# A change to a kernel

A Trainium2 kernel in raw Bass. Each change is traced through the code before it is run; then its result is given, and at the end why.

## The inputs

From the reference program:

~~~python
kernel_name = 'mk_recurrent_d4_jaxref_r8_ac92a5'
~~~

The reference program's inputs, by name, type and shape:

~~~text
L0_attn_x: float32 [2, 1024, 128]
L0_attn_g1: float32 [128]
L0_attn_b1: float32 [128]
L0_attn_Wqkv_a: float32 [128, 384]
L0_attn_bqkv_a: float32 [384]
L0_attn_Wp_a: float32 [128, 128]
L0_attn_bp_a: float32 [128]
L0_attn_Wqkv_s: float32 [128, 384]
L0_attn_bqkv_s: float32 [384]
L0_attn_Wo_s: float32 [128, 128]
L0_attn_bo_s: float32 [128]
L0_attn_Wo: float32 [128, 128]
L0_attn_bo: float32 [128]
L0_attn_gm: float32 [128]
L0_attn_bm: float32 [128]
L0_attn_W1: float32 [128, 512]
L0_attn_b1m: float32 [512]
L0_attn_W2: float32 [512, 128]
L0_attn_b2m: float32 [128]
L0_ffn_router_w: float32 [128, 8]
L0_ffn_router_b: float32 [8]
L0_ffn_w1: float32 [8, 128, 512]
L0_ffn_b1: float32 [8, 512]
L0_ffn_w2: float32 [8, 512, 128]
L0_ffn_b2: float32 [8, 128]
L1_attn_Wq: float32 [1024, 128]
L1_attn_Wk: float32 [1024, 128]
L1_attn_Wv: float32 [1024, 128]
L1_attn_Wlr: float32 [32, 128]
L1_attn_Wbeta: float32 [32, 128]
L1_attn_Wo: float32 [128, 1024]
L1_attn_W_in_init: float32 [1, 64, 16, 64]
L1_attn_W_out_init: float32 [1, 64, 16, 64]
L1_ffn_W_sw: float32 [128, 8]
L1_ffn_b_sw: float32 [8]
L1_ffn_W1: float32 [8, 128, 512]
L1_ffn_b1: float32 [8, 512]
L1_ffn_W2: float32 [8, 512, 128]
L1_ffn_b2: float32 [8, 128]
L2_attn_w_qkv: float32 [128, 384]
L2_attn_b_qkv: float32 [384]
L2_attn_w_out: float32 [128, 128]
L2_attn_b_out: float32 [128]
L2_attn_w_gate: float32 [128, 128]
L2_attn_b_gate: float32 [128]
L2_attn_pos_bias: float32 [44, 16]
L2_ffn_g1: float32 [128]
L2_ffn_g2: float32 [128]
L2_ffn_wq: float32 [128, 128]
L2_ffn_wk: float32 [128, 32]
L2_ffn_wv: float32 [128, 32]
L2_ffn_wo: float32 [128, 128]
L2_ffn_gate: float32 [128, 4]
L2_ffn_w1: float32 [4, 128, 384]
L2_ffn_w2: float32 [4, 384, 128]
L2_ffn_w3: float32 [4, 128, 384]
L3_attn_Wq: float32 [128, 128]
L3_attn_Wk: float32 [128, 128]
L3_attn_Wv: float32 [128, 128]
L3_attn_Wu: float32 [128, 128]
L3_attn_bu: float32 [128]
L3_ffn_router_W: float32 [128, 15]
L3_ffn_router_b: float32 [15]
L3_ffn_sW1: float32 [128, 128]
L3_ffn_sb1: float32 [128]
L3_ffn_sW2: float32 [128, 128]
L3_ffn_sb2: float32 [128]
L3_ffn_eW1: float32 [15, 128, 128]
L3_ffn_eb1: float32 [15, 128]
L3_ffn_eW2: float32 [15, 128, 128]
L3_ffn_eb2: float32 [15, 128]
~~~

## The kernel

This version passes the check below. Parts that the changes do not touch are left out, as marked.

~~~python
from contextlib import ExitStack
import numpy as np
import concourse.bass as bass
from concourse import mybir
F32 = mybir.dt.float32
BF16 = mybir.dt.bfloat16
ACT = mybir.ActivationFunctionType
ALU = mybir.AluOpType
AX = mybir.AxisListType
P = 128
T = 2048
SL = 512
NS = T // SL
N = 1024
class Kit:
    pass
def layer_norm(nc, tag, kit, src, dst, gain_dram=None, rms=False):
    tiles = T // P
    with nc.cleanup_on_exit(), ExitStack() as ctx:
        sb = lambda name, shape: ctx.enter_context(nc.sbuf_tensor(f"{tag}_{name}", shape, F32))
# ... lines 21 to 24 left out
        ps = [ctx.enter_context(nc.psum_tensor(f"{tag}_ps{s}", [P, SL], F32)) for s in range(NS)]
        ps_var = ctx.enter_context(nc.psum_tensor(f"{tag}_psvar", [P, tiles], F32))
        sem = lambda name: nc.alloc_semaphore(f"{tag}_{name}")
        loaded, mean_ready, centered, squared, var_ready = (sem(n) for n in ("loaded", "mean_ready", "centered", "squared", "var_ready"))
        chain, var_in, std_ready, diag_ready, spread, scaled = (sem(n) for n in (
            "chain", "var_in", "std_ready", "diag_ready", "spread", "scaled"))
# ... lines 31 to 37 left out
                def _(sp):
                    sp.dma_start(gain[:, 0:n_gain], gain_dram).then_inc(loaded, 16)
                    sp.wait_ge(loaded, 16)
            @block.tensor
            def _(pe):
                if not rms:
                    for s in range(NS):
                        pe.matmul(ps[s][:, :], kit.mean[:, :], src[:, s * SL:(s + 1) * SL], start=True, stop=True).then_inc(mean_ready, 1)
                for t in range(tiles):
                    if t % 4 == 0:
                        pe.wait_ge(squared, t // 4 + 1)
                    mm = pe.matmul(ps_var[:, t:t + 1], sq[:, t * P:(t + 1) * P], kit.mean[:, 0:1], start=True, stop=True)
                mm.then_inc(var_ready, 1)
                for s in range(NS):
                    pe.wait_ge(diag_ready, s + 1)
                    pe.matmul(ps[s][:, :], kit.ones[:, :], diag[:, 4 * s:4 * s + 4, :], start=True, stop=True).then_inc(spread, 1)
            @block.scalar
            def _(ac):
                for s in range(NS):
                    if not rms:
                        ac.wait_ge(centered, s + 1)
                    ac.activation(sq[:, s * SL:(s + 1) * SL], base[:, s * SL:(s + 1) * SL], ACT.Square).then_inc(squared, 1)
                ac.wait_ge(var_in, 1)
                ac.activation(inv[:, :], var[:, :], ACT.Sqrt).then_inc(std_ready, 1)
# ... lines 62 to 100 left out
        ps = [ctx.enter_context(nc.psum_tensor(f"{tag}_ps{s}", [P, SL], F32)) for s in range(NS)]
        sem = lambda name: nc.alloc_semaphore(f"{tag}_{name}")
# ... lines 103 to 106 left out
            def _(sp):
                sp.dma_start(w[:, :, :], w_dram).then_inc(loaded, 16)
                sp.dma_start(cols[:, :], columns_dram).then_inc(loaded, 16)
                sp.wait_ge(loaded, 32)
            @block.tensor
            def _(pe):
                pe.wait_ge(loaded, 32)
                for n, (terms, bias, act, rows, out, add) in enumerate(jobs):
                    for s in range(NS):
                        if n:
                            pe.wait_ge(emptied, (n - 1) * NS + s + 1)
                        for i, (k, src) in enumerate(terms):
                            mm = pe.matmul(ps[s][0:rows, :], w[:, k, 0:rows], ins[src](s),
                                           start=i == 0, stop=i == len(terms) - 1)
                        mm.then_inc(product_ready, 1)
            @block.scalar
            def _(ac):
                ac.wait_ge(loaded, 32)
                for n, (terms, bias, act, rows, out, add) in enumerate(jobs):
                    for s in range(NS):
                        ac.wait_ge(product_ready, n * NS + s + 1)
                        target = ps[s][0:rows, :] if add else out[:, s * SL:(s + 1) * SL]
                        if bias is None:
                            ins_ = ac.activation(target, ps[s][0:rows, :], ACT.Copy if act is None else act)
                        else:
                            ins_ = ac.activation(target, ps[s][0:rows, :], ACT.Identity if act is None else act,
                                                 bias=cols[0:rows, bias:bias + 1])
                        ins_.then_inc(added if add else emptied, 1)
            if any(j[5] for j in jobs):
                @block.vector
                def _(ve):
                    k = 0
                    for n, (terms, bias, act, rows, out, add) in enumerate(jobs):
                        if add:
                            for s in range(NS):
                                k += 1
                                ve.wait_ge(added, k)
                                part = out[:, s * SL:(s + 1) * SL]
                                ve.tensor_tensor(part, ps[s][0:rows, :], part, ALU.add).then_inc(emptied, 1)
def slices_of(a):
    return lambda s: a[:, s * SL:(s + 1) * SL]
def heads_of(out_all, g):
    return lambda s: out_all[:, (s // 2) * 4 + g, (s % 2) * SL:(s % 2 + 1) * SL]
def values(nc, tag, kit, xin, wv_dram, bias_dram, key_heads, v_all, function=None):
# ... lines 151 to 154 left out
        ps = [ctx.enter_context(nc.psum_tensor(f"{tag}_ps{i}", [P, 4, nv], F32)) for i in range(4)]
        sem = lambda name: nc.alloc_semaphore(f"{tag}_{name}")
# ... lines 157 to 159 left out
            def _(sp):
                sp.dma_start(w[:, :], wv_dram).then_inc(loaded, 16)
                sp.dma_start(bias[:, :], bias_dram.broadcast_to([P, nv])).then_inc(loaded, 16)
                sp.wait_ge(loaded, 32)
            @block.gpsimd
            def _(po):
                po.memset(v_all[:, :, :, :, 9:32], 0.0).then_inc(filled, 1)
                po.memset(v_all[:, :, :, :, 8:9], 1.0).then_inc(filled, 1)
            @block.tensor
            def _(pe):
                pe.wait_ge(loaded, 32)
                for i in range(4):
                    for k in range(4):
                        t = 4 * i + k
                        mm = pe.matmul(ps[i][:, k, :], xin[:, t * P:(t + 1) * P], w[:, :], start=True, stop=True)
                    mm.then_inc(product_ready, 1)
            @block.vector
            def _(ve):
                ve.wait_ge(loaded, 32)
                for t in range(16):
                    if t % 4 == 0:
                        ve.wait_ge(product_ready, t // 4 + 1)
                    b, kt = t // 8, t % 8
                    ve.tensor_tensor(v_all[:, b * 4:b * 4 + 4, kt, :, 0:8],
                                     ps[t // 4][:, t % 4, :].rearrange("p (g h e) -> p g h e", g=4, h=key_heads),
                                     bias[:, :].rearrange("p (g h e) -> p g h e", g=4, h=key_heads), ALU.add).then_inc(placed, 1)
def query_parts(nc, tag, kit, xin, w_dram, bias_dram, rows, slots, dest, rope_dram=None):
    nw = 2 if rope_dram is not None else 1
    with nc.cleanup_on_exit(), ExitStack() as ctx:
        sb = lambda name, shape, dt=F32: ctx.enter_context(nc.sbuf_tensor(f"{tag}_{name}", shape, dt))
# ... lines 190 to 193 left out
        part = [sb(f"part{i}", [rows, T], BF16) for i in range(3)]
        rope = [sb(f"rope{i}", [rows, N]) for i in range(2)] if nw == 2 else []
        ps = [ctx.enter_context(nc.psum_tensor(f"{tag}_ps{s}", [rows, SL], F32)) for s in range(NS * nw)]
        sem = lambda name: nc.alloc_semaphore(f"{tag}_{name}")
# ... lines 198 to 202 left out
            def _(sp):
                sp.dma_start(w[:, :], w_dram).then_inc(loaded, 16)
                if bias_dram is not None:
                    sp.dma_start(bias[:, :], bias_dram).then_inc(loaded, 16)
                for i, r in enumerate(rope):
                    sp.dma_start(r[:, :], rope_dram[i, 0:rows]).then_inc(loaded, 16)
                for i, p in enumerate(slots):
                    sp.wait_ge(split, (1, 3, 4)[p])
                    sp.dma_start(dest[:, i * E8:(i + 1) * E8, :, :].rearrange("b e h n -> (e h) b n"),
                                 part[p][:, :].rearrange("r (b n) -> r b n", b=2)).then_inc(stored, 16)
                sp.wait_ge(stored, 16 * len(slots))
            @block.tensor
            def _(pe):
                pe.wait_ge(loaded, 16 * loads)
                for k in range(nw):
                    for s in range(NS):
                        pe.matmul(ps[k * NS + s][:, :], w[:, k * rows:(k + 1) * rows], xin[:, s * SL:(s + 1) * SL],
                                  start=True, stop=True).then_inc(product_ready, 1)
            if nw == 1:
                @block.scalar
                def _(ac):
                    for s in range(NS):
                        ac.wait_ge(product_ready, s + 1)
                        if bias_dram is None:
                            ac.activation(full[:, s * SL:(s + 1) * SL], ps[s][:, :], ACT.Copy).then_inc(whole, 1)
                        else:
                            ac.activation(full[:, s * SL:(s + 1) * SL], ps[s][:, :], ACT.Identity, bias=bias[:, 0:1]).then_inc(whole, 1)
# ... lines 230 to 247 left out
def route(nc, tag, kit, xn, router_dram, bias_dram, experts, top, mode, gates, gate_dram, total, capacity=None):
    E = experts
    tiles = T // P
    with nc.cleanup_on_exit(), ExitStack() as ctx:
        sb = lambda name, shape, dt=F32: ctx.enter_context(nc.sbuf_tensor(f"{tag}_{name}", shape, dt))
# ... lines 253 to 262 left out
        sem = lambda name: nc.alloc_semaphore(f"{tag}_{name}")
        loaded, logits_ready, shifted, exp_done, chain, gates_ready, turned, gates_in, stored = (sem(n) for n in (
            "loaded", "logits_ready", "shifted", "exp_done", "chain", "gates_ready", "turned", "gates_in", "stored"))
        chosen, counted, filled = sem("chosen"), sem("counted"), sem("filled")
        with nc.Block() as block:
            @block.sync
            def _(sp):
                sp.dma_start(w[:, :], router_dram).then_inc(loaded, 16)
                sp.dma_start(bias[:, :], bias_dram.broadcast_to([P, E])).then_inc(loaded, 16)
                sp.wait_ge(gates_in, NS)
                sp.dma_start(gate_dram, gates[0:total, :]).then_inc(stored, 16)
                sp.wait_ge(stored, 16)
# ... lines 275 to 294 left out
            def _(ac):
                ac.wait_ge(shifted, 1)
                ac.activation(p[:, :, :], p[:, :, :], ACT.Exp).then_inc(exp_done, 1)
                for s in range(NS):
                    ac.wait_ge(turned, s + 1)
                    ac.activation(gates[0:total, s * SL:(s + 1) * SL], ps_t[s][:, :], ACT.Copy).then_inc(gates_in, 1)
            @block.vector
            def _(ve):
# ... lines 303 to 322 left out
                lower = kit.lower[:, :, :][:, 0:E, 0:E].unsqueeze(1).broadcast_to([P, tiles, E, E])
# ... lines 324 to 343 left out
def residual(nc, tag, x, s_out, result, plus=None, dropped_dram=None, xn=None):
    with nc.cleanup_on_exit(), ExitStack() as ctx:
        drop = ctx.enter_context(nc.sbuf_tensor(f"{tag}_drop", [P, T], F32))
        sem = lambda name: nc.alloc_semaphore(f"{tag}_{name}")
        loaded, complete, silu_done, multiplied, updated = (sem(n) for n in ("loaded", "complete", "silu_done", "multiplied", "updated"))
        masked = sem("masked")
        with nc.Block() as block:
            if dropped_dram is not None:
                @block.sync
                def _(sp):
                    sp.dma_start(drop[:, :], dropped_dram.broadcast_to([P, T])).then_inc(loaded, 16)
                    sp.wait_ge(loaded, 16)
            @block.scalar
            def _(ac):
                for s in range(NS):
                    part = slice(s * SL, (s + 1) * SL)
                    if plus is not None or dropped_dram is not None:
                        ac.wait_ge(complete, s + 1)
                    ac.activation(result[:, part], result[:, part], ACT.Silu).then_inc(silu_done, 1)
            @block.vector
            def _(ve):
                if dropped_dram is not None:
                    ve.wait_ge(loaded, 16)
                for s in range(NS):
                    part = slice(s * SL, (s + 1) * SL)
# ... lines 369 to 374 left out
                for s in range(NS):
                    part = slice(s * SL, (s + 1) * SL)
# ... lines 377 to 380 left out
def add_to(nc, tag, a, b, out):
    with nc.cleanup_on_exit():
        added = nc.alloc_semaphore(f"{tag}_added")
        with nc.Block() as block:
            @block.vector
            def _(ve):
                for s in range(NS):
                    part = slice(s * SL, (s + 1) * SL)
                    ve.tensor_tensor(out[:, part], a[:, part], b[:, part], ALU.add).then_inc(added, 1)
def linear_attention(nc, tag, kit, xin, w_dram, cols_dram, v_all, out_all):
    chunks = N // P
    with nc.cleanup_on_exit(), ExitStack() as ctx:
        sb = lambda name, shape, dt=F32: ctx.enter_context(nc.sbuf_tensor(f"{tag}_{name}", shape, dt))
# ... lines 394 to 401 left out
        rec = sb("rec", [P, SL])
# ... lines 403 to 405 left out
        ps_o = ctx.enter_context(nc.psum_tensor(f"{tag}_o", [P, 4, P], F32))
# ... lines 407 to 409 left out
        sem = lambda name: nc.alloc_semaphore(f"{tag}_{name}")
        loaded, product_ready, biased, clipped, exp_done, feature = (sem(n) for n in (
            "loaded", "product_ready", "biased", "clipped", "exp_done", "feature"))
        split_ready, a_ready, masked, turned, ktok_in, num_ready, num_in, den_ready, u_ready, chain, state_ready = (
            sem(n) for n in ("split_ready", "a_ready", "masked", "turned", "ktok_in", "num_ready", "num_in",
                             "den_ready", "u_ready", "chain", "state_ready"))
        clipped_high, updated, inverted = sem("clipped_high"), sem("updated"), sem("inverted")
        with nc.Block() as block:
            @block.sync
            def _(sp):
                sp.dma_start(w[:, :, :], w_dram).then_inc(loaded, 16)
                sp.dma_start(cols[:, :], cols_dram).then_inc(loaded, 16)
                sp.wait_ge(loaded, 32)
# ... lines 423 to 530 left out
def mixture(nc, tag, xn, gates, w1_dram, w2_dram, b2_dram, gate_dram, result, experts, chunks, act,
# ... lines 532 to 538 left out
    with nc.cleanup_on_exit(), ExitStack() as ctx:
        sb = lambda name, shape, dt=F32: ctx.enter_context(nc.sbuf_tensor(f"{tag}_{name}", shape, dt))
# ... lines 541 to 546 left out
        ps_o = [ctx.enter_context(nc.psum_tensor(f"{tag}_pso{s}", [P, SL], F32)) for s in range(NS)]
        sem = lambda name: nc.alloc_semaphore(f"{tag}_{name}")
# ... lines 549 to 560 left out
        with nc.Block() as block:
# ... lines 562 to 566 left out
            def _(sp):
                sp.dma_start(b2[:, :], b2_dram).then_inc(b2_in, 16)
                for u in range(group):
                    load(sp, u, u)
                if turns > 1:
                    with sp.Fori(0, turns - 1) as it:
                        for u in range(group):
                            sp.wait_ge(added, it * step_count + ((u + 1) * per + 1))
                            load(sp, u, it * group + (u + group))
                sp.wait_ge(b2_in, 16)
                for u in range(group):
                    sp.wait_ge(expert_in[u], 48 * turns)
# ... lines 579 to 616 left out
            if act_scale != 1.0:
                @block.gpsimd
                def _(po):
                    with po.Fori(0, turns) as it:
                        for u in range(group):
                            po.wait_ge(expert_in[u], it * 48 + 48)
                            po.sem_inc(passed, 1)
                            po.tensor_scalar(w1[u][:, F:F + chunks], w1[u][:, F:F + chunks], act_scale, None, ALU.mult).then_inc(scaled, 1)
                            po.tensor_scalar(gate[u][:, :], gate[u][:, :], 1.0 / act_scale, None, ALU.mult).then_inc(scaled, 1)
            @block.vector
            def _(ve):
                with ve.Fori(0, turns) as it:
                    for k, (u, s, c) in enumerate(steps):
# ... lines 630 to 632 left out
                        part = hidden[:, k % ring, :]
                        if gated_unit:
                            ve.tensor_tensor(part, ps_h[(k % ring) * kinds + 1][:, :], part, ALU.mult).then_inc(lifted, 1)
                            ve.wait_ge(lifted, it * step_count + (k + 1))
                        ve.tensor_tensor(part, part, gate[u][:, s * SL:(s + 1) * SL], ALU.mult).then_inc(gated, 1)
                ve.wait_ge(added, turns * step_count + 1)
                for s in range(NS):
                    ve.tensor_copy(result[:, s * SL:(s + 1) * SL], ps_o[s][:, :]).then_inc(evacuated, 1)
GH = 4
E8 = 8
# ... lines 643 to 681 left out
def attend(nc, tag, mode, scale, q_dram, k_dram, v_all, key_heads, out_all, kit, slots=4):
    groups = 8
    nparts = 1 if mode == "window" else 2
    hw = 4 if mode == "window" else 2
    width = 1024 // hw
    steps = score_steps(mode)
    uses = max_uses(mode)
# ... lines 689 to 695 stand in the diff
    plan, given = [], 0
    for k in range(nst):
        upto = min(len(uses), (len(uses) * (k + 1) + spread - 1) // spread)
        row = [("max", i) for i in range(given, upto)]
# ... lines 700 to 709 stand in the diff
    with nc.cleanup_on_exit(), ExitStack() as ctx:
        sb = lambda name, shape, dt=F32: ctx.enter_context(nc.sbuf_tensor(f"{tag}_{name}", shape, dt))
        sem = lambda name: nc.alloc_semaphore(f"{tag}_{name}")
        qst = [sb(f"qst{u}", [P, GH * N], BF16) for u in range(slots)]
        kst = [sb(f"kst{u}", [P, key_heads, N], BF16) for u in range(slots)]
        val = [sb(f"val{u}", [P, 8, key_heads, 32]) for u in range(slots)]
        prob = [sb(f"prob{r}", [P, GH, width]) for r in range(2)]
# ... lines 717 to 728 stand in the diff
        small_free = sem("small_free")
        hi_done = sem("hi_done")
        column_done = sem("column_done")
        scores_ready = sem("scores_ready")
# ... lines 733 to 739 stand in the diff
            pe.wait_ge(small_free, small_of(it, u, n - 2 if n >= 3 else 0))
            return n % 3
        def steps_of(it, u, k):
            return it * (slots * nst) + (u * nst + k)
        def exps_of(it, u, e):
            return it * (slots * nexp) + (u * nexp + e)
        def slices_of(it, u, s):
            return it * (slots * 2) + (u * 2 + s)
        with nc.Block() as block:
            def load(sp, u, b):
                sp.dma_start(qst[u][0:ROWS, :].rearrange("r (h n) -> r h n", h=GH),
                             q_dram[bass.ds(b, 1), :, GH * u:GH * u + GH, :].rearrange("b r h n -> (b r) h n")).then_inc(staged[u], 16)
                sp.dma_start(kst[u][0:ROWS, :, :],
                             k_dram[bass.ds(b, 1), :, key_heads * u:key_heads * (u + 1), :].rearrange("b r h n -> (b r) h n")).then_inc(staged[u], 16)
                sp.dma_start(val[u][:, :, :, :], v_all[:, bass.ds(b * 4 + u, 1), :, :, :].rearrange("p g t h c -> p (g t) h c")).then_inc(staged[u], 16)
            def shift(sp, u, count):
                sp.wait_ge(small_free, count)
                for part in range(2):
# ... lines 758 to 765 stand in the diff
                    for u in range(slots):
                        shift(sp, (u + 1) % slots, small_of(it, u, turn_at + 1))
                        sp.wait_ge(probs_used, steps_of(it, u, nst + 2))
                        load(sp, u, (it + 1) % 2)
# ... lines 770 to 783 stand in the diff
                    kh = h if key_heads == GH else 0
                    mm = pe.matmul(ps_s[bank][:, col:col + nk], qst[u][0:ROWS, h * N + qt * P:h * N + (qt + 1) * P],
                                   kst[u][0:ROWS, kh, k0:k0 + nk], start=True, stop=mask is None, skip_group_check=True)
                    if mask is not None:
                        mm = pe.matmul(ps_s[bank][:, col + nk - mask[1]:col + nk], kit.ident_bf[:, :],
                                       kit.mask_qk[:, mask[0]:mask[0] + mask[1]], start=False, stop=True,
                                       skip_group_check=True)
                    col += 2 * P
                return mm
# ... lines 793 to 799 stand in the diff
                        pe.wait_ge(small_free, n - 2)
                    max_matmuls(pe, 0, use, n % 3).then_inc(small_ready, 1)
                pe.wait_ge(column_done, 1)
                pe.transpose(ps_s[len(uses) % 3][0:GH * 8, 0:P], mcol[:, :], kit.ident[:, :]).then_inc(small_ready, 1)
                with pe.Fori(0, groups // slots) as it:
                    for u in range(slots):
                        nu = (u + 1) % slots
# ... lines 807 to 813 stand in the diff
                                for blk in range(blocks):
                                    if e == 0:
                                        pe.wait_ge(probs_ready, exps_of(it, u, 1))
                                    elif e >= 2:
                                        pe.wait_ge(probs_ready, exps_of(it, u, e))
                                    for jj in range(hw):
                                        j = blk * hw + jj
                                        kh = j if key_heads == GH else 0
                                        mm = pe.matmul(ps_st[e % 2][:, jj, c0:c0 + w], kst[u][:, kh, kt * P:(kt + 1) * P],
                                                       qst[u][:, j * N + s * SL + off:j * N + s * SL + off + w],
                                                       start=True, stop=mask is None, skip_group_check=True)
                                        if mask is not None:
                                            mm = pe.matmul(ps_st[e % 2][:, jj, c0:c0 + mask[1]], kit.ident_bf[:, :],
                                                           kit.mask_kq[:, mask[0]:mask[0] + mask[1]], start=False,
# ... lines 828 to 833 stand in the diff
                                first = k == 1 or steps[k - 2][0] != s
                                if first:
                                    pe.wait_ge(o_copied, slices_of(it, u, s + 1))
                                pe.wait_ge(probs_ready, exps_of(it, u, k * blocks + 1))
                                for j in range(GH):
                                    kh = j if key_heads == GH else 0
                                    mm = pe.matmul(ps_o[32 * j:32 * j + 32, off:off + w], val[u][:, kt, kh, :],
# ... lines 841 to 867 stand in the diff
                        for k, (s, kt, off, w, mask) in enumerate(steps):
                            c0 = 0 if mode == "window" else off
                            for blk in range(blocks):
                                ac.wait_ge(scores_ready, exps_of(it, u, e + 1))
                                if blk == 0 and k == 0:
# ... lines 873 to 881 left out
            def reduce_use(ve, use, bank):
                h, qt, k0, nk, mask, part = use[0]
# ... lines 884 to 889 left out
                return ve.tensor_reduce(mpart[:, i:i + 2, 0], ps_s[bank][:, :].rearrange("p (a k) -> p a k", a=2), AX.X, ALU.max)
            def split_max(ve, bank, hi_count):
                ve.tensor_scalar(mhl[:, 0, :], ps_s[bank][0:GH * 8, 0:P], -1.0, None, ALU.mult).then_inc(hi_done, 1)
                ve.wait_ge(hi_done, hi_count)
                ve.scalar_tensor_tensor(mhl[:, 1, :], ps_s[bank][0:GH * 8, 0:P], -1.0, mhl[:, 0, :], ALU.mult,
# ... lines 895 to 901 stand in the diff
                    ve.wait_ge(small_ready, n + 1)
                    reduce_use(ve, use, n % 3).then_inc(small_free, 1)
                ve.wait_ge(small_free, len(uses))
                ve.tensor_reduce(mcol[:, :], mpart[:, :, :], AX.X, ALU.max).then_inc(column_done, 1)
                ve.wait_ge(small_ready, start)
                split_max(ve, len(uses) % 3, 2)
                with ve.Fori(0, groups // slots) as it:
                    for u in range(slots):
                        for n, (what, i) in enumerate(order):
                            bank = n % 3
                            ve.wait_ge(small_ready, small_of(it, u, n + 1))
                            if what == "max":
                                reduce_use(ve, uses[i], bank).then_inc(small_free, 1)
                                if i == len(uses) - 1:
                                    ve.wait_ge(small_free, small_of(it, u, n + 1))
                                    ve.tensor_reduce(mcol[:, :], mpart[:, :, :], AX.X, ALU.max).then_inc(column_done, 1)
# ... lines 918 to 928 stand in the diff
F = 64
def fast_weights(nc, tag, xn, wqk, wv, wo, win0, wout0, woutT0, decay_in, decay_out, rate_in, rate_out, y, ident):
    with nc.cleanup_on_exit(), ExitStack() as ctx:
        sb = lambda name, shape, dt=F32: ctx.enter_context(nc.sbuf_tensor(f"{tag}_{name}", shape, dt))
        sem = lambda name: nc.alloc_semaphore(f"{tag}_{name}")
# ... lines 934 to 984 left out
        with nc.Block() as block:
# ... lines 986 to 998 left out
            def turn(pe, bank, sources):
# ... lines 1000 to 1239 left out
def dilated_attention(nc, tag, kit, xin, w_dram, cols_dram, taps_dram, y):
# ... lines 1241 to 1244 left out
    with nc.cleanup_on_exit(), ExitStack() as ctx:
        sb = lambda name, shape, dt=F32: ctx.enter_context(nc.sbuf_tensor(f"{tag}_{name}", shape, dt))
# ... lines 1247 to 1264 left out
        sem = lambda name: nc.alloc_semaphore(f"{tag}_{name}")
        loaded, padded, projected, placed = sem("loaded"), sem("padded"), sem("projected"), sem("placed")
        chain, tap_shifted, tap_exp, tap_sum, tap_ln = (sem(n) for n in ("chain", "tap_shifted", "tap_exp", "tap_sum", "tap_ln"))
        multiplied, used, scores_ready, shifted, exp_done, probs_ready = (sem(n) for n in (
            "multiplied", "used", "scores_ready", "shifted", "exp_done", "probs_ready"))
        turned, turned_in, spread, weighted, added, gate_ready, gated, out_ready, out_in = (sem(n) for n in (
# ... lines 1271 to 1275 left out
        with nc.Block() as block:
            @block.sync
            def _(sp):
                sp.dma_start(w[:, :, :], w_dram).then_inc(loaded, 16)
                sp.dma_start(cols[:, :], cols_dram).then_inc(loaded, 16)
                sp.dma_start(pb[:, :, :], taps_dram.broadcast_to([P, taps, H])).then_inc(loaded, 16)
                sp.wait_ge(loaded, 48)
# ... lines 1283 to 1369 left out
            def _(ve):
                done = [0]
                def link(ins):
                    done[0] += 1
                    ins.then_inc(chain, 1)
                    ve.wait_ge(chain, done[0])
# ... lines 1376 to 1392 left out
                for s in range(NS):
# ... lines 1394 to 1403 left out
                    ve.tensor_copy(att[:, :, n_in, :], bias[:, n_in, :].unsqueeze(1).broadcast_to([P, 4, H])).then_inc(scores_ready, 1)
# ... lines 1405 to 1415 left out
                    for i, off in enumerate(SHIFTS):
                        k = s * n_in + i
                        ve.wait_ge(spread, k + 1)
# ... lines 1419 to 1428 left out
def chunk_rates(nc, tag, kit, xin, w_dram, rate_dram, decay_dram, decay_in, decay_out, rate_in, rate_out):
    K4 = 64
    chunks = N // 64
    with nc.cleanup_on_exit(), ExitStack() as ctx:
        sb = lambda name, shape, dt=F32: ctx.enter_context(nc.sbuf_tensor(f"{tag}_{name}", shape, dt))
# ... lines 1434 to 1436 left out
        ps = [ctx.enter_context(nc.psum_tensor(f"{tag}_ps{s}", [K4, SL], F32)) for s in range(NS)]
        sem = lambda name: nc.alloc_semaphore(f"{tag}_{name}")
        loaded, ready, sigmoid_done, summed, scaled, stored, spread = (sem(n) for n in (
            "loaded", "ready", "sigmoid_done", "summed", "scaled", "stored", "spread"))
        with nc.Block() as block:
            @block.sync
            def _(sp):
# ... lines 1444 to 1453 left out
                for kind in range(2):
                    rate, decay = ((rate_in, decay_in), (rate_out, decay_out))[kind]
                    for half in range(2):
                        r = slice(64 * half, 64 * half + 64)
                        sp.dma_start(rate[r, :, :], rate_dram[kind, half:half + 1].broadcast_to([64, chunks, 16])).then_inc(spread, 16)
                        sp.dma_start(decay[r, :, :, :], decay_dram[kind, half:half + 1].broadcast_to([64, chunks, 8, 2])).then_inc(spread, 16)
                sp.wait_ge(spread, 16 * 8)
            @block.tensor
            def _(pe):
                pe.wait_ge(loaded, 16)
                for s in range(NS):
                    pe.matmul(ps[s][:, :], w[:, :], xin[:, s * SL:(s + 1) * SL], start=True, stop=True).then_inc(ready, 1)
            @block.scalar
            def _(ac):
                for s in range(NS):
                    ac.wait_ge(ready, s + 1)
                    ac.activation(sig[:, s * SL:(s + 1) * SL], ps[s][:, :], ACT.Sigmoid).then_inc(sigmoid_done, 1)
            @block.vector
            def _(ve):
                ve.wait_ge(sigmoid_done, NS)
                ve.tensor_reduce(mean[:, :, :], sig[:, :].rearrange("p (b c n) -> p b c n", b=2, c=chunks), AX.X, ALU.add).then_inc(summed, 1)
                ve.wait_ge(summed, 1)
                ve.tensor_scalar(mean[:, :, :], mean[:, :, :], kit.columns[0:K4, 2:3], None, ALU.mult).then_inc(scaled, 1)
def load_constants(nc, ctx, kit, a):
# ... lines 1478 to 1487 stand in the diff
        with nc.Block() as block:
            @block.sync
            def _(sp):
                for name, tile in loads.items():
                    sp.dma_start(tile[:], a["c_" + name]).then_inc(loaded, 16)
                sp.dma_start(masks[:, :], a["c_masks"]).then_inc(loaded, 16)
                sp.wait_ge(loaded, 16 * (len(loads) + 1))
            @block.vector
            def _(ve):
                ve.wait_ge(loaded, 16 * (len(loads) + 1))
                ve.tensor_copy(kit.ident_bf[:, :], kit.ident[:, :]).then_inc(converted, 1)
                ve.tensor_copy(kit.mask_kq[:, :], masks[:, 0:2 * P]).then_inc(converted, 1)
                ve.tensor_copy(kit.mask_qk[:, :], masks[:, 2 * P:4 * P]).then_inc(converted, 1)
def move(nc, tag, pairs):
    with nc.cleanup_on_exit():
        moved = nc.alloc_semaphore(f"{tag}_moved")
        with nc.Block() as block:
            @block.sync
            def _(sp):
                for dst, src in pairs:
                    sp.dma_start(dst, src).then_inc(moved, 16)
                sp.wait_ge(moved, 16 * len(pairs))
class Buffers:
    pass
def layer0_attention(nc, kit, a, m):
    h = m.g
    layer_norm(nc, "l0n1", kit, m.xn, h, a["l0_ln1"])
    with ExitStack() as ctx:
        v_all = ctx.enter_context(nc.sbuf_tensor("l0_v", [P, 8, 8, GH, 32], F32))
        out_all = ctx.enter_context(nc.sbuf_tensor("l0_out", [P, 8, N], F32))
        query_parts(nc, "l0q", kit, h, a["l0_wq"], a["l0_bq"], P, PARTS_Q, kit.q_dram)
# ... lines 1519 to 1524 stand in the diff
        values(nc, "l0sv", kit, h, a["l0_wsv"], a["l0_bsv"], GH, v_all)
        linear_attention(nc, "l0s", kit, h, a["l0_wsqk"], a["l0_bsqk"], v_all, out_all)
        project(nc, "l0sp", [(terms, 0, None, P, m.s, True)], outs, a["l0_wos"], a["l0_bos"])
    project(nc, "l0m", [([(0, 0)], 0, None, P, m.g, False)], [slices_of(m.s)], a["l0_wo"], a["l0_bo"])
# ... lines 1529 to 1532 left out
        one = ctx.enter_context(nc.sbuf_tensor("l0_one", [1, T], F32))
# ... lines 1534 to 1544 left out
        sb = lambda name, shape: ctx.enter_context(nc.sbuf_tensor(f"l1_{name}", shape, F32))
# ... lines 1546 to 1560 left out
def layer2_attention(nc, kit, a, m):
    with ExitStack() as ctx:
        kit.spread = ctx.enter_context(nc.sbuf_tensor("l2_spread", [P, 8, P], F32))
        move(nc, "l2c", [(kit.spread[:, :, :], a["c_spread"])])
        dilated_attention(nc, "l2", kit, m.xn, a["l2_w"], a["l2_cols"], a["l2_taps"], m.s)
def layer2_ffn(nc, kit, a, m):
    layer_norm(nc, "f2n1", kit, m.xn, m.g, a["f2_g1"], rms=True)
    with ExitStack() as ctx:
        v_all = ctx.enter_context(nc.sbuf_tensor("f2_v", [P, 8, 8, 1, 32], F32))
        out_all = ctx.enter_context(nc.sbuf_tensor("f2_out", [P, 8, N], F32))
        query_parts(nc, "f2q", kit, m.g, a["f2_wq"], None, P, PARTS_Q, kit.q_dram, a["c_rope_q"])
# ... lines 1572 to 1577 stand in the diff
    with ExitStack() as ctx:
        norm = ctx.enter_context(nc.sbuf_tensor("f2_norm", [P, T], F32))
        moe = ctx.enter_context(nc.sbuf_tensor("f2_moe", [P, T], F32))
        gates = ctx.enter_context(nc.sbuf_tensor("f2_gates", [16, T], F32))
# ... lines 1582 to 1585 left out
def layer3_attention(nc, kit, a, m):
    with ExitStack() as ctx:
        v_all = ctx.enter_context(nc.sbuf_tensor("l3_v", [P, 8, 8, GH, 32], F32))
        out_all = ctx.enter_context(nc.sbuf_tensor("l3_out", [P, 8, N], F32))
        query_parts(nc, "l3q", kit, m.xn, a["l3_wq"], None, P, PARTS_Q, kit.q_dram)
# ... lines 1591 to 1596 stand in the diff
    with ExitStack() as ctx:
        gates = ctx.enter_context(nc.sbuf_tensor("f3_gates", [16, T], F32))
        route(nc, "f3r", kit, m.xn, a["f3_router"], a["f3_router_b"], 15, 3, "plain", gates, kit.gate_dram[0:16, :], 16)
        mixture(nc, "f3", m.xn, gates, a["f3_w1"], a["f3_w2"], a["f3_b2"], kit.gate_dram, m.g, 16, 1, ACT.Relu)
# ... lines 1601 to 1604 left out
    kit, m = Kit(), Buffers()
    scratch = lambda name, shape, dt: nc.dram_tensor(name, shape, dt).ap()
    kit.q_dram = scratch("q_parts", [2, ROWS, 16, N], BF16)
    kit.k_dram = scratch("k_parts", [2, ROWS, 16, N], BF16)
    kit.k4_dram = scratch("k4_parts", [2, ROWS, 4, N], BF16)
    kit.gate_dram = scratch("gate_rows", [16, T], F32)
    kit.rate_dram = scratch("rates", [2, 2, NC, 2 * HP], F32)
    kit.decay_dram = scratch("decays", [2, 2, NC, HP, 2], F32)
# ... lines 1613 to 1623 left out
        move(nc, "y", [(out, m.x[:, :])])
def shape_constants():
    f = np.float32
    c = {}
# ... lines 1628 to 1633 stand in the diff
    col = p[None, None]
    head = 4 * np.arange(4)[None, :, None] + col // 32
    c["blocks"] = ((p[:, None, None] // E8 == head) & (col % 32 <= E8)).astype(f)
    c["head4"] = ((p[:, None] // E8) % 4 == np.arange(4)[None]).astype(f)
    c["heads"] = ((p[:, None] // E8 == np.arange(16)[None]) * f(E8 ** -0.5)).astype(f)
    scale = np.where(p < 32, 0.001 / 64, 0.9 / 64)
    c["columns"] = np.stack([np.full(P, 1e-5), np.full(P, 1.1920928955078125e-07), scale], 1).astype(f)
    lower = np.arange(16)[None, :] < np.arange(16)[:, None]
# ... lines 1642 to 1662 left out
    def by_dim(w, heads=16):
        return w.reshape(w.shape[:-1] + (heads, E8)).swapaxes(-1, -2).reshape(w.shape)
    def rotated(w, heads=16):
# ... lines 1666 to 1672 left out
        e, _, f = w.shape
        return np.concatenate([w, b.reshape(e, f // P, P).transpose(0, 2, 1)], 2)
    def experts2(w):
        e, f, _ = w.shape
# ... lines 1677 to 1743 left out
~~~

## The check

Each version is built for the chip and then run in the instruction-level simulator with its race detector on. The run must end, and the outputs must be finite and agree with the reference within bounds. A version can fail by a data race, a semaphore race, a deadlock, NaN or inf, wrong values, a read of memory that it has not written, or a refusal by the build. The simulator fills memory that was never written with NaN and refuses most reads of bytes that still belong to an earlier tile.

## Change 1, to the kernel above

~~~diff
--- before.py
+++ after.py
@@ -689,7 +689,7 @@
     blocks = GH // hw
     nst = len(steps)
     nexp = nst * blocks
-    small = len(uses) + 1 + 2
+    small = len(uses) + 1
     start = len(uses) + 1
     slice_end = [max(k for k, st in enumerate(steps) if st[0] == s) for s in range(2)]
     spread = max(1, int(nst * 0.85))
@@ -700,10 +700,7 @@
         given = upto
         if k == spread:
             row.append(("turn", 0))
-        if k == slice_end[0] + 2:
-            row.append(("den", 0))
         plan.append(row)
-    plan.append([("den", 1)])
     order = [x for row in plan for x in row]
     turn_at = order.index(("turn", 0))
     assert len(order) == small
@@ -717,12 +714,10 @@
         mpart = sb("mpart", [P, GH * 8, nparts])
         mcol = sb("mcol", [P, GH * 8])
         mhl = sb("mhl", [GH * 8, 2, P], BF16)
-        osb = sb("osb", [P, SL])
-        rec = sb("rec", [P, SL])
         ps_st = [ctx.enter_context(nc.psum_tensor(f"{tag}_st{r}", [P, hw, width], F32)) for r in range(2)]
         ps_o = ctx.enter_context(nc.psum_tensor(f"{tag}_o", [P, SL], F32))
         ps_s = [ctx.enter_context(nc.psum_tensor(f"{tag}_s{r}", [P, SL], F32)) for r in range(3)]
-        cleared = sem("cleared")
+        cleared = [sem(f"cleared{u}") for u in range(slots)]
         staged = [sem(f"staged{u}") for u in range(slots)]
         shift_in = [sem(f"shift_in{u}") for u in range(slots)]
         small_ready = sem("small_ready")
@@ -733,7 +728,6 @@
         probs_ready = sem("probs_ready")
         probs_used = sem("probs_used")
         o_copied = sem("o_copied")
-        osb_free = sem("osb_free")
         def small_of(it, u, n):
             return it * (slots * small) + (start + u * small + n)
         def small_bank(pe, it, u, n):
@@ -758,8 +752,8 @@
                     sp.dma_start(qst[u][ROWS + part:ROWS + part + 1, :], mhl[:, part, :]).then_inc(shift_in[u], 16)
             @block.sync
             def _(sp):
-                sp.wait_ge(cleared, 3 * slots)
                 for u in range(slots):
+                    sp.wait_ge(cleared[u], 3)
                     load(sp, u, 0)
                 shift(sp, 0, start)
                 with sp.Fori(0, groups // slots) as it:
@@ -770,14 +764,16 @@
                 for u in range(slots):
                     sp.wait_ge(staged[u], 48 * (groups // slots + 1))
                     sp.wait_ge(shift_in[u], 32 * (groups // slots + (u == 0)))
+            def clear(eng, u):
+                eng.memset(qst[u][:, :], 0.0).then_inc(cleared[u], 1)
+                eng.memset(kst[u][:, :, :], 0.0).then_inc(cleared[u], 1)
+                eng.wait_ge(cleared[u], 2)
+                eng.memset(kst[u][32:64, :, :], 1.0).then_inc(cleared[u], 1)
+                eng.wait_ge(cleared[u], 3)
             @block.gpsimd
             def _(po):
-                for u in range(slots):
-                    po.memset(qst[u][:, :], 0.0).then_inc(cleared, 1)
-                    po.memset(kst[u][:, :, :], 0.0).then_inc(cleared, 1)
-                po.wait_ge(cleared, 2 * slots)
-                for u in range(slots):
-                    po.memset(kst[u][32:64, :, :], 1.0).then_inc(cleared, 1)
+                for u in range(2, slots):
+                    clear(po, u)
             def max_matmuls(pe, u, use, bank):
                 col = 0
                 for h, qt, k0, nk, mask, part in use:
@@ -793,7 +789,6 @@
             @block.tensor
             def _(pe):
                 pe.sem_inc(probs_used, 2)
-                pe.wait_ge(cleared, 3 * slots)
                 pe.wait_ge(staged[0], 48)
                 for n, use in enumerate(uses):
                     if n >= 3:
@@ -807,7 +802,19 @@
                         pe.wait_ge(staged[nu], it * 48 + (96 if nu == 0 else 48))
                         pe.wait_ge(shift_in[u], it * 32 + 32)
                         e = n = 0
+                        def fill(row):
+                            nonlocal n
+                            for what, i in row:
+                                bank = small_bank(pe, it, u, n)
+                                if what == "max":
+                                    max_matmuls(pe, nu, uses[i], bank).then_inc(small_ready, 1)
+                                else:
+                                    pe.wait_ge(column_done, it * slots + (u + 2))
+                                    pe.transpose(ps_s[bank][0:GH * 8, 0:P], mcol[:, :], kit.ident[:, :]).then_inc(small_ready, 1)
+                                n += 1
                         for k in range(nst + 1):
+                            row = plan[k] if k < nst else []
+                            cuts = [len(row) * c // (blocks + 1) for c in range(blocks + 2)]
                             if k < nst:
                                 s, kt, off, w, mask = steps[k]
                                 c0 = 0 if mode == "window" else off
@@ -828,6 +835,7 @@
                                                            stop=True, skip_group_check=True)
                                     mm.then_inc(scores_ready, 1)
                                     e += 1
+                                    fill(row[cuts[blk]:cuts[blk + 1]])
                             if k >= 1:
                                 s, kt, off, w, mask = steps[k - 1]
                                 c0 = 0 if mode == "window" else off
@@ -841,27 +849,15 @@
                                                    prob[(k - 1) % 2][:, j, c0:c0 + w], start=first,
                                                    stop=k - 1 in slice_end, skip_group_check=True)
                                 mm.then_inc(probs_used, 1)
-                            for what, i in plan[k]:
-                                if what == "max":
-                                    bank = small_bank(pe, it, u, n)
-                                    max_matmuls(pe, nu, uses[i], bank).then_inc(small_ready, 1)
-                                elif what == "turn":
-                                    bank = small_bank(pe, it, u, n)
-                                    pe.wait_ge(column_done, it * slots + (u + 2))
-                                    pe.transpose(ps_s[bank][0:GH * 8, 0:P], mcol[:, :], kit.ident[:, :]).then_inc(small_ready, 1)
-                                else:
-                                    bank = small_bank(pe, it, u, n)
-                                    pe.wait_ge(o_copied, slices_of(it, u, i + 2))
-                                    pe.matmul(ps_s[bank][:, :], kit.den_sel[:, :], osb[:, :], start=True, stop=True).then_inc(small_ready, 1)
-                                n += 1
+                            fill(row[cuts[blocks]:])
             @block.scalar
             def _(ac):
                 ac.sem_inc(probs_ready, 1)
                 ac.sem_inc(o_copied, 1)
                 def copy_out(it, u, s):
                     ac.wait_ge(probs_used, steps_of(it, u, slice_end[s] + 3))
-                    ac.wait_ge(osb_free, slices_of(it, u, s + 1))
-                    ac.activation(osb[:, :], ps_o[:, :], ACT.Copy).then_inc(o_copied, 1)
+                    ac.activation(out_all[:, bass.ds(it * slots + u, 1), s * SL:(s + 1) * SL].rearrange("p g n -> p (g n)"),
+                                  ps_o[:, :], ACT.Copy).then_inc(o_copied, 1)
                 with ac.Fori(0, groups // slots) as it:
                     for u in range(slots):
                         e = 0
@@ -895,7 +891,8 @@
                                         ALU.subtract).then_inc(small_free, 1)
             @block.vector
             def _(ve):
-                ve.sem_inc(osb_free, 1)
+                clear(ve, 0)
+                clear(ve, 1)
                 ve.memset(mpart[:, :, :], -3.0e38).then_inc(hi_done, 1)
                 ve.wait_ge(hi_done, 1)
                 for n, use in enumerate(uses):
@@ -918,11 +915,53 @@
                             elif what == "turn":
                                 ve.wait_ge(shift_in[u], it * 32 + 32)
                                 split_max(ve, bank, it * slots + (u + 3))
-                            else:
-                                ve.reciprocal(rec[:, :], ps_s[bank][:, :]).then_inc(small_free, 1)
-                                ve.wait_ge(small_free, small_of(it, u, n + 1))
-                                ve.tensor_tensor(out_all[:, bass.ds(it * slots + u, 1), i * SL:(i + 1) * SL].rearrange("p g n -> p (g n)"),
-                                                 osb[:, :], rec[:, :], ALU.mult).then_inc(osb_free, 1)
+def normalise(nc, tag, kit, out_all, extra=0.0):
+    tiles = N // P
+    with nc.cleanup_on_exit(), ExitStack() as ctx:
+        rec = ctx.enter_context(nc.sbuf_tensor(f"{tag}_rec", [P, 8 * tiles, GH], F32))
+        wide = [ctx.enter_context(nc.sbuf_tensor(f"{tag}_wide{i}", [P, 4, GH, 32], F32)) for i in range(4)]
+        ps_den = ctx.enter_context(nc.psum_tensor(f"{tag}_den", [P, 8 * tiles, GH], F32))
+        ps = [ctx.enter_context(nc.psum_tensor(f"{tag}_ps{i}", [P, SL], F32)) for i in range(4)]
+        sem = lambda name: nc.alloc_semaphore(f"{tag}_{name}")
+        sums_ready, chain, inverted, widened, spread, divided = (sem(n) for n in (
+            "sums_ready", "chain", "inverted", "widened", "spread", "divided"))
+        with nc.Block() as block:
+            @block.tensor
+            def _(pe):
+                for g in range(8):
+                    for t in range(tiles):
+                        mm = pe.matmul(ps_den[:, g * tiles + t, :], out_all[:, g, t * P:(t + 1) * P], kit.den_col[:, :], start=True, stop=True)
+                mm.then_inc(sums_ready, 1)
+                for k in range(16):
+                    pe.wait_ge(widened, k + 1)
+                    if k >= 4:
+                        pe.wait_ge(divided, k - 3)
+                    for t in range(4):
+                        mm = pe.matmul(ps[k % 4][:, t * P:(t + 1) * P], wide[k % 4][:, t, :, :].rearrange("p j e -> p (j e)"),
+                                       kit.ident[:, :], start=True, stop=True)
+                    mm.then_inc(spread, 1)
+            @block.scalar
+            def _(ac):
+                for k in range(16):
+                    if k % 8 == 0:
+                        ac.wait_ge(inverted, k // 8 + 1)
+                    if k >= 4:
+                        ac.wait_ge(spread, k - 3)
+                    ac.activation(wide[k % 4][:, :, :, :], rec[:, 4 * k:4 * k + 4, :].unsqueeze(3).broadcast_to([P, 4, GH, 32]),
+                                  ACT.Copy).then_inc(widened, 1)
+            @block.vector
+            def _(ve):
+                ve.wait_ge(sums_ready, 1)
+                for half in range(2):
+                    part = slice(4 * tiles * half, 4 * tiles * (half + 1))
+                    if extra:
+                        ve.tensor_scalar(rec[:, part, :], ps_den[:, part, :], extra, None, ALU.add).then_inc(chain, 1)
+                        ve.wait_ge(chain, half + 1)
+                    ve.reciprocal(rec[:, part, :], rec[:, part, :] if extra else ps_den[:, part, :]).then_inc(inverted, 1)
+                for k in range(16):
+                    ve.wait_ge(spread, k + 1)
+                    part = out_all[:, k // 2, (k % 2) * SL:(k % 2 + 1) * SL]
+                    ve.tensor_tensor(part, part, ps[k % 4][:, :], ALU.mult).then_inc(divided, 1)
 CH = 64
 NC = N // CH
 HP = 8
@@ -1478,10 +1517,11 @@
     sb = lambda name, shape, dt=F32: ctx.enter_context(nc.sbuf_tensor(f"const_{name}", shape, dt))
     kit.ident, kit.den_sel, kit.mean, kit.ones, kit.upto = (sb(n, [P, P]) for n in ("ident", "den_sel", "mean", "ones", "upto"))
     kit.blocks, kit.head4, kit.heads = sb("blocks", [P, 4, P]), sb("head4", [P, 4]), sb("heads", [P, 16])
+    kit.den_col = sb("den_col", [P, GH])
     kit.columns, kit.lower = sb("columns", [P, 3]), sb("lower", [P, 16, 16])
     kit.ident_bf, kit.mask_kq, kit.mask_qk = sb("ident_bf", [P, P], BF16), sb("mask_kq", [P, 2 * P], BF16), sb("mask_qk", [P, 2 * P], BF16)
     loads = dict(ident=kit.ident, den_sel=kit.den_sel, mean=kit.mean, ones=kit.ones, upto=kit.upto, blocks=kit.blocks,
-                 head4=kit.head4, heads=kit.heads, columns=kit.columns, lower=kit.lower)
+                 den_col=kit.den_col, head4=kit.head4, heads=kit.heads, columns=kit.columns, lower=kit.lower)
     with nc.cleanup_on_exit(), ExitStack() as inner:
         masks = inner.enter_context(nc.sbuf_tensor("const_masks", [P, 4 * P], F32))
         loaded, converted = nc.alloc_semaphore("const_loaded"), nc.alloc_semaphore("const_converted")
@@ -1519,6 +1559,7 @@
         query_parts(nc, "l0k", kit, h, a["l0_wk"], a["l0_bk"], P, PARTS_K, kit.k_dram)
         values(nc, "l0v", kit, h, a["l0_wv"], a["l0_bv"], GH, v_all)
         attend(nc, "l0a", "window", E8 ** -0.5, kit.q_dram, kit.k_dram, v_all, GH, out_all, kit)
+        normalise(nc, "l0d", kit, out_all)
         outs = [heads_of(out_all, g) for g in range(4)]
         terms = [(g, g) for g in range(4)]
         project(nc, "l0p", [(terms, 0, None, P, m.s, False)], outs, a["l0_wp"], a["l0_bp"])
@@ -1572,6 +1613,7 @@
         query_parts(nc, "f2k", kit, m.g, a["f2_wk"], None, 32, PARTS_K, kit.k4_dram, a["c_rope_k"])
         values(nc, "f2v", kit, m.g, a["f2_wv"], a["c_zero_row"][:, 0:32], 1, v_all)
         attend(nc, "f2a", "causal", E8 ** -0.5, kit.q_dram, kit.k4_dram, v_all, 1, out_all, kit)
+        normalise(nc, "f2d", kit, out_all)
         project(nc, "f2p", [([(g, g) for g in range(4)], 0, None, P, m.g, False)], [heads_of(out_all, g) for g in range(4)],
                 a["f2_wo"], a["c_zero_col"])
     add_to(nc, "f2x", m.g, m.xn, m.g)
@@ -1591,6 +1633,7 @@
         query_parts(nc, "l3k", kit, m.xn, a["l3_wk"], None, P, PARTS_K, kit.k_dram)
         values(nc, "l3v", kit, m.xn, a["l3_wv"], a["c_zero_row"][:, 0:P], GH, v_all)
         attend(nc, "l3a", "full", P ** -0.5, kit.q_dram, kit.k_dram, v_all, GH, out_all, kit)
+        normalise(nc, "l3d", kit, out_all)
         project(nc, "l3p", [([(g, g) for g in range(4)], 0, None, P, m.s, False)], [heads_of(out_all, g) for g in range(4)],
                 a["l3_wu"], a["l3_bu"])
 def layer3_ffn(nc, kit, a, m):
@@ -1628,6 +1671,7 @@
     c["ident"] = np.eye(P, dtype=f)
     p = np.arange(P)
     c["den_sel"] = (p[:, None] == 32 * (p[None] // 32) + E8).astype(f)
+    c["den_col"] = (p[:, None] == 32 * np.arange(GH)[None] + E8).astype(f)
     c["mean"] = np.full((P, P), 1.0 / P, f)
     c["ones"] = np.ones((P, P), f)
     c["upto"] = (p[:, None] <= p[None]).astype(f)
~~~

### Trace

1. Hunks in order.
 - `small` loses 2; the `("den", …)` plan entries and the extra plan row go.
 - `osb`, `rec`, `osb_free` go; `cleared` becomes a list, one semaphore per slot.
 - SP waits `cleared[u]` for 3 before each first load.
 - `clear(eng, u)` is new; Pool takes slots 2 and 3, Vector slots 0 and 1; PE loses its `cleared` wait.
 - `fill(row)` spreads max/turn work between score blocks and after PV.
 - `copy_out` writes `out_all` straight from `ps_o`.
 - `normalise` is new: `rec`, `wide` ×4, `ps_den`, `ps` ×4, six semaphores.
 - `den_col` constant is added, loaded and generated; three calls to `normalise` follow `attend`.

2. Plan and count. Rows give all uses by k = spread−1, since `upto` reaches len(uses) there. Row k = spread holds only `("turn", 0)`. `order` has len(uses)+1 entries, equal to `small`, so the assert holds, and `turn_at` = len(uses). Vector increments `small_free` len(uses) times by reductions plus once in `split_max`, so per slot it gains `small`. The prologue gives len(uses)+1 = `start`. `small_of` agrees at u=0, at u=3, and at it=1 (start + 4·small).

3. Does `fill` cover each row exactly once and in order? With blocks = 2 and a row of 3, cuts are 0,1,2,3: slices [0:1], [1:2], then `row[cuts[blocks]:]` = [2:]. A row of 1 gives 0,0,0,1, so the turn goes after PV, as before. With blocks = 1, a row of 1 gives 0,0,1. At k = nst the row is empty and `plan[nst]` is not indexed. `nonlocal n` binds the PE function's `n`, set by `e = n = 0`; Vector's `bank = n % 3` walks the same order. Covered.

4. Can the earlier max work deadlock PE? A max waits in `small_bank` for `small_free` at n−2; Vector reaches it from `small_ready`, which PE has already raised. The turn waits `column_done`, raised after Vector finishes the maxima. Vector's turn waits `shift_in[u]`, which PE itself already waited on at the start of this slot. Nothing in that chain waits for ACT or for the PV still to be issued. No cycle.

5. Bank reuse. Bank n%3 at n=3 waits count n−2 = 1, so use 0 is reduced. For n<3 the wait is the whole previous slot, including its `split_max`. `ps_st` takes 4 banks (two tiles of 4 KiB), `ps_o` 1, `ps_s` 3: eight. Interposed start flags touch only `ps_s` banks, and each score block is complete before its fill, so no open group is cleared.

6. Clearing. Does PE reading the cleared rows need its removed wait? SP now waits `cleared[u]` ≥ 3, then loads; PE waits `staged[0]` ≥ 48, and `staged[nu]` for the others. The chain memset → cleared → SP → DMA → staged → PE covers qst and kst. Within `clear`, two memsets raise 2, the wait for 2 precedes the ones in rows 32:64, so the overlapping writes are ordered. Vector does slots 0 and 1, Pool 2 and 3, with separate semaphores. The shift DMA on SP follows all loads in program order, each behind its clear wait. Vector's next work uses other tiles.

7. `copy_out`. ACT reads PSUM and writes SBUF fp32, legal. Index it·4+u runs 0..7 over the 8 groups. The wait for `probs_used` at slice_end+3 equals the initial 2 plus slice_end+1 completed steps. With `osb_free` removed, each slice has its own destination, so no reuse remains. PE's `o_copied` wait is 1 at slice 0 (from `sem_inc`), 2 at slice 1, and 9 at it=1, u=0: 1 + 8 copies. Closed. All four 32-row bands of `ps_o` are written by PV (j = 0..3), so no row of `out_all` is unwritten.

8. `normalise`, sums. lhsT is `out_all[:, g, 128 queries]`, rhs `den_col` [P,4] with a one at row 32j+8, so `ps_den[n, g*8+t, j]` is head j's denominator. Each N=4 matmul starts afresh in one bank; the Trainium skill's PSUM page says a start clears bits, not data, so earlier columns survive. 64·4·4 = 1024 bytes, inside a bank. The last matmul alone increments `sums_ready`; the skill's TensorE page states matmuls complete in program order, so 1 means all 64.

9. Could `ps[0]` straddle a bank after a 1024-byte `ps_den`? In `values` at nv = 32, each of four tensors is 512 bytes, and Vector adds from one while PE writes the next with no order between them. If they were packed in one bank, that passing version would collide. That points to bank-sized placement, so five banks here.

10. `normalise`, spread. `wide[n, t, j, e]` = rec[n, 4k+t, j]; as lhsT against the identity it yields partition 32j+e, column n. Index 4k+t for k=5, t=2 is 22: g=2, tile 6. `out_all[:, 5//2, 512:1024]` tile 4+2 = 6. Matches. At k=15 the index runs 60..63, the end. `extra` is 0.0, so the reciprocal reads `ps_den` directly; the denominators are sums of exponentials taken through the ones column, as in the replaced path.

11. Orders in `normalise`. ACT at k=0 waits `inverted` 1 (rec 0..31, k 0..7), at k=8 waits 2. At k=4 it waits `spread` 1 before rewriting `wide[0]`; PE waits `divided` 1 before rewriting `ps[0]`. At k=15 both counts are 12, group 11 in the same slot. Vector waits `spread` k+1 before the in-place multiply; PE's reads of `out_all` finished before `sums_ready`. Vector's read of the second half of `ps_den` overlaps PE writes to `ps`, other banks. One PSUM input per Vector op. ACT's zero-step source has three free dimensions.

12. Constant and space. `den_col` is [128,4], loaded under `c_den_col`; the wait uses len(loads). Whether the input list picks up new `c` names is in lines left out. `normalise` needs about 9 KiB after `attend` frees its far larger tiles; `attend` shrinks by 4 KiB. Rows 32j+8 still become 1 and rows 9..31 stay 0, as in the old product.

13. No fault was found. The riskiest access is PE's read of slots 0 and 1 after dropping its clear wait, closed by `sp.wait_ge(cleared[u], 3)` before the loads; next is the placement of `ps` after the half-bank `ps_den`. The forecast is a pass.

Verdict before the run: it passes the check (chance of passing: 87 in 100).

### Result

The version passed the check.

## Why change 1 passed

A near version failed with a data race:

~~~text
RaceCondition: Serialization hazard (Pool instruction with Q7 core 0 writing SBUF partitions 32-47 then Pool instruction with Q7 core 2 writing SBUF partitions 32-47): the earlier instruction is Pool instruction #9 and engine Pool is only synchronized with Pool instructions through #8 when the current instruction issues; two Q7 cores both reading, or both writing, the same 16 SBUF partitions at the same time can corrupt data and hang the Pool engine (seen on trn2 hardware). Make the Pool engine wait for the earlier instruction's completion before it issues the current one.
Earlier instruction:
[cut]
~~~

From that version to this one:

~~~diff
--- before.py
+++ after.py
@@ -770,4 +770,5 @@
                 eng.wait_ge(cleared[u], 2)
                 eng.memset(kst[u][32:64, :, :], 1.0).then_inc(cleared[u], 1)
+                eng.wait_ge(cleared[u], 3)
             @block.gpsimd
             def _(po):
~~~

The narrowest point is the handover on Pool from `clear(po, 2)` to `clear(po, 3)`. The last fill of one slot is `eng.memset(kst[u][32:64, :, :], 1.0)`. Its operand starts at partition 32, so Q7 core 0 writes 32-47. The next Pool memset is `eng.memset(qst[u][:, :], 0.0)` for slot 3. It starts at partition 0, so core 2 writes 32-47. The tiles differ, yet the cores touch the same 16 partitions.

`eng.wait_ge(cleared[u], 3)` holds Pool until the ones memset has completed. The near version lacks only that line, and its message reports core 0 then core 2 writing partitions 32-47. Its printed part names no tensors, so slot 2's ones memset and slot 3's `qst` memset are the likely pair.

The rule comes from the message: two cores must not write the same 16 partitions at once. The Trainium skill's GPSIMD page adds that consecutive Pool instructions are no barrier between cores. Inside `clear`, the wait for 2 orders the start-0 memsets before the start-32 one. The earlier kernel ran all start-0 memsets, then `po.wait_ge(cleared, 2 * slots)`, then all start-32 ones, so within that block it never returned from 32 to 0.

The trace in hindsight. The outcome was reached, but the narrowest risk was not examined. Step 6 checked the overlap inside one `clear`, "the wait for 2 precedes the ones in rows 32:64", and never the Pool neighbours across slots 2 and 3 or the purpose of the final wait. Step 13 therefore ranked PE's dropped clear wait first.

Recounted and holding: cuts 0,1,2,3; `o_copied` 9; 1024 bytes of `ps_den`; index 22; counts of 12 at k=15; about 9 KiB for `normalise`.

Step 9 inferred bank-sized placement from `values`, and step 12 left the input list for `c_den_col` to left-out lines. The pass settles the input list for the build and the simulator; it agrees with the placement but does not by itself show it, and a chip was not run.

To carry over. When Pool memsets are regrouped per buffer, compare start partitions of neighbouring Pool instructions even on different tiles. Where the start changes and different Q7 cores meet the same 16 partitions, look for a completion wait between them.
